# A change to a kernel

A Trainium2 kernel in raw Bass. Each change is traced through the code before it is run; then its result is given, and at the end why.

## The inputs

From the reference program:

~~~python
kernel_name = 'mk_gnn_preln_d4_gnn_r64_2df694'
~~~

The reference program's inputs, by name, type and shape:

~~~text
x: float32 [50000, 128]
src: int32 [12500]
dst: int32 [12500]
edge_attr_128: float32 [12500, 128]
L0_gnn_W: float32 [128, 128]
L0_gnn_att_src: float32 [4, 32]
L0_gnn_att_dst: float32 [4, 32]
L0_gnn_bias: float32 [128]
L1_gnn_u: float32 [32, 128]
L1_gnn_W1: float32 [256, 128]
L1_gnn_b1: float32 [128]
L1_gnn_W2: float32 [128, 128]
L1_gnn_b2: float32 [128]
L2_gnn_W: float32 [128, 128]
L2_gnn_b: float32 [128]
L3_gnn_W1: float32 [128, 256]
L3_gnn_att_src1: float32 [4, 64]
L3_gnn_att_dst1: float32 [4, 64]
L3_gnn_bias1: float32 [256]
L3_gnn_W2: float32 [256, 128]
L3_gnn_att_src2: float32 [1, 128]
L3_gnn_att_dst2: float32 [1, 128]
L3_gnn_bias2: float32 [128]
~~~

## The kernel

This version passes the check below. Parts that the changes do not touch are left out, as marked.

~~~python
from contextlib import ExitStack
import concourse.bass as bass
from concourse import mybir
F32 = mybir.dt.float32
I32 = mybir.dt.int32
ALU = mybir.AluOpType
ACT = mybir.ActivationFunctionType
AX = mybir.AxisListType.X
P = 128
D = 128
TG = 4
NS = 4
# ... lines 13 to 16 left out
def past(eng, sem, value):
    if isinstance(value, int) and value <= 0:
        return
    eng.wait_ge(sem, value)
class Chain:
    def __init__(self, eng, sem):
        self.eng, self.sem, self.base, self.n, self.before, self.per_body, self.i = eng, sem, 0, 0, 0, None, None
    def body(self, i):
        if isinstance(i, int) and i == 0:
            self.before = self.base = self.n
        elif isinstance(i, int) and self.i == i - 1:
            self.base = self.base + self.n
        else:
            self.per_body = self.per_body or self.n
            self.base = self.before + i * self.per_body
        self.n, self.i = 0, i if isinstance(i, int) else None
    def add(self, ins):
        ins.then_inc(self.sem, 1)
        self.n += 1
        return self.n
    def upto(self, n):
# ... lines 38 to 66 stand in the diff
    chain.upto(last)
    alone(chain.eng)
    for j in range(tiles):
        last = chain.eng.bn_aggr(mv[:, j, :], stats[:, j, :])
    return last
def layer_rstd(chain, mv, ve, rs, half):
# ... lines 73 to 79 stand in the diff
                                       ALU.subtract, ALU.mult)
    return last
def layer_shift(eng, nm, mv, rs):
    return eng.scalar_tensor_tensor(out=nm[:, :], in0=mv[:, :, 0], scalar=-1.0, in1=rs[:, :],
                                    op0=ALU.mult, op1=ALU.mult)
def norm_rows(act, out, x, rs, nm):
    for j in range(TG):
        last = act.activation(out[:, j, :], x[:, j, :], ACT.Relu, bias=nm[:, j:j + 1], scale=rs[:, j:j + 1])
    return last
def leaky_relu(dve, out, z):
    return dve.scalar_tensor_tensor(out=out, in0=z, scalar=SLOPE, in1=z, op0=ALU.mult, op1=ALU.max)
class Net:
    pass
def load_weights(nc, ctx, a):
    w = Net()
    def sb(name, shape, dt=F32):
        return ctx.enter_context(nc.sbuf_tensor(name, shape, dt))
    H0 = a["L0_gnn_att_src"].shape[0]
    H3 = a["L3_gnn_att_src1"].shape[0]
    C3 = a["L3_gnn_W1"].shape[1] // P
    w.H0, w.H3, w.C3 = H0, H3, C3
    w.w0 = sb("w0", [P, D + 2 * H0])
    w.w1x = sb("w1x", [P, D])
    w.w1e = sb("w1e", [P, D])
    w.w1b = sb("w1b", [P, D])
    w.w2 = sb("w2", [P, D])
    w.w2raw = sb("w2raw", [P, D])
    w.w3 = sb("w3", [P, C3 * P + 2 * H3])
    w.w4 = sb("w4", [P, C3, D + 2])
    w.b0 = sb("b0", [P, D])
    w.b1 = sb("b1", [P, 1])
    w.b1b = sb("b1b", [P, D])
    w.b2 = sb("b2", [P, D])
    w.b3 = sb("b3", [P, C3])
    w.b3row = sb("b3row", [P, C3 * P])
# ... lines 115 to 121 stand in the diff
        prod = tmp.enter_context(nc.sbuf_tensor("prod", [P, 8, C3 * P], F32))
        w2t = tmp.enter_context(nc.psum_tensor("w2t", [P, D], F32))
        loaded = tmp.enter_context(nc.semaphore("weights_loaded"))
        ident_step = tmp.enter_context(nc.semaphore("ident_step"))
        prod_ready = tmp.enter_context(nc.semaphore("prod_ready"))
        w2_turned = tmp.enter_context(nc.semaphore("w2_turned"))
        block = tmp.enter_context(nc.Block())
        def rows(ap):
            return ap.rearrange("(a n) -> a n", a=1).to_broadcast([P, ap.shape[0]])
        loads = [
            (w.w0[:, 0:D], a["L0_gnn_W"]), (w.w1x[:, :], a["L1_gnn_W1"][0:D, :]),
            (w.w1e[:, :], a["L1_gnn_W1"][D:2 * D, :]), (w.w1b[:, :], a["L1_gnn_W2"]),
            (w.w2raw[:, :], a["L2_gnn_W"]), (w.w3[:, 0:C3 * P], a["L3_gnn_W1"]),
# ... lines 135 to 144 left out
        def _(sp):
            for dst, src in loads:
                sp.dma_start(dst, src).then_inc(loaded, 16)
        @block.gpsimd
        def _(pool):
            pool.memset(w.half[:, :], -0.5)
            pool.memset(w.ones[:, :], 1.0)
            pool.memset(w.ident[:, :], 0.0).then_inc(ident_step, 1)
            pool.wait_ge(ident_step, 1)
            pool.affine_select(out=w.ident[:, :], in_=w.ident[:, :], compare_op=ALU.not_equal, fill=1.0,
                               base=0, pattern=[[-1, P]], channel_multiplier=1).then_inc(ident_step, 1)
        @block.tensor
        def _(pe):
            pe.wait_ge(ident_step, 2)
            pe.wait_ge(loaded, 16 * len(loads))
            pe.transpose(w2t[:, :], w.w2raw[:, :], w.ident[:, :]).then_inc(w2_turned, 1)
        @block.vector
        def _(dve):
# ... lines 163 to 170 left out
            for n, (weight, row, heads, out) in enumerate(folds):
                width = weight.shape[1]
                dve.tensor_tensor(prod[:, n, 0:width], weight, row, ALU.mult).then_inc(prod_ready, 1)
# ... lines 174 to 180 left out
def dense_pass(nc, w, x_dram, tables, out_dram):
    t2_dram, t3_dram, t4_dram = tables
    N = x_dram.shape[0]
# ... lines 184 to 188 left out
    with ExitStack() as ctx:
        def sb(name, shape, dt=F32):
            return [ctx.enter_context(nc.sbuf_tensor(f"d_{name}{s}", shape, dt)) for s in range(NS)]
        def pb(name, shape):
            return [ctx.enter_context(nc.psum_tensor(f"d_{name}{s}", shape, F32)) for s in range(NS)]
        def sem(name):
            return ctx.enter_context(nc.semaphore("d_" + name))
# ... lines 196 to 204 left out
        H = sb("h", [P, TG, D])
        HT = sb("ht", [P, TG, P])
# ... lines 207 to 217 left out
        ST = [sb(f"st{k}", [P, TG, 6]) for k in range(4)]
        MV = [sb(f"mv{k}", [P, TG, 2]) for k in range(4)]
        VE = [sb(f"ve{k}", [P, TG]) for k in range(4)]
        RS = [sb(f"rs{k}", [P, TG]) for k in range(4)]
        NM = [sb(f"nm{k}", [P, TG]) for k in range(4)]
        PA = pb("pa", [P, TG, 2 * D])
        PT = [banks(pa)[:, 0] for pa in PA]
        PB = [banks(pa)[:, 1] for pa in PA]
# ... lines 226 to 231 left out
        stats_ready = [sem(f"stats_ready{k}") for k in range(4)]
        rstd_ready = [sem(f"rstd_ready{k}") for k in range(4)]
        shift_ready = [sem(f"shift_ready{k}") for k in range(4)]
        h_ready = [sem(f"h_ready{k}") for k in range(4)]
        turned = [sem(f"turned{k}") for k in range(4)]
        ht_ready = [sem(f"ht_ready{k}") for k in range(4)]
# ... lines 238 to 255 left out
            def load(u, s, r):
                past(sp, x1_ready, u + 1 - NS)
                sp.dma_start(X[s][:, :, :], rows(x_dram, u)).then_inc(x_loaded[s], 16)
            def store(dram, tile, ready, stored):
                def stage(u, s, r):
                    sp.wait_ge(ready, u + 1)
                    lo = skip if last_group(u) else 0
                    sp.dma_start(rows(dram, u)[lo:P], tile[s][lo:P, :, :]).then_inc(stored[s], 16)
# ... lines 264 to 273 left out
            def rstd(k):
                def stage(u, s, r):
                    pool.wait_ge(stats_ready[k], u + 1)
                    layer_rstd(chain, MV[k][s], VE[k][s][:, :], RS[k][s][:, :], w.half[:, :])\
                        .then_inc(rstd_ready[k], 1)
                return stage
# ... lines 280 to 300 left out
        def _(act):
            chain = Chain(act, None)
            def turn(k):
                def stage(u, s, r):
                    act.wait_ge(turned[k], u + 1)
                    act.activation(HT[s][:, :, :], PT[s][:, :, :], ACT.Copy).then_inc(ht_ready[k], 1)
                return stage
# ... lines 308 to 329 left out
            def g(u, s, r):
# ... lines 331 to 333 left out
                act.activation(G[s][:, :, :], PA[s][:, :, 0:D + 2], ACT.Copy).then_inc(g_ready, 1)
# ... lines 335 to 338 left out
        def _(pe):
            chain = Chain(pe, None)
            def turn(k):
                def stage(u, s, r):
                    pe.wait_ge(h_ready[k], u + 1)
                    if k == 0:
                        past(pe, g_ready, u + 1 - NS)
                    for j in range(TG):
                        last = pe.transpose(PT[s][:, j, :], H[s][:, j, :], w.ident[:, :])
                    last.then_inc(turned[k], 1)
                return stage
            def mm(k, weight, acc, done):
                def stage(u, s, r):
                    pe.wait_ge(ht_ready[k], u + 1)
                    for j in range(TG):
                        last = pe.matmul(acc[s][:, j, :], HT[s][:, j, :], weight, start=True, stop=True)
                    last.then_inc(done, 1)
                return stage
            def mm1(u, s, r):
                pe.wait_ge(ht_ready[1], u + 1)
                pe.matmul(PB[s][:, :, :], w.w1x[:, :], HT[s][:, :, :], start=True, stop=True).then_inc(mm1_done, 1)
# ... lines 360 to 364 left out
            def mm3(u, s, r):
                pe.wait_ge(ht_ready[3], u + 1)
# ... lines 367 to 383 left out
        def _(dve):
# ... lines 385 to 389 left out
            def stats(k):
                def stage(u, s, r):
                    if k == 0:
                        dve.wait_ge(x_loaded[s], 16 * (r + 1))
                    else:
                        dve.wait_ge(layer_in_ready[k], u + 1)
                    layer_stats(chain, layer_in[k][s], ST[k][s], MV[k][s], TG).then_inc(stats_ready[k], 1)
                return stage
            def shift(k):
                def stage(u, s, r):
                    dve.wait_ge(rstd_ready[k], u + 1)
                    dve.scalar_tensor_tensor(out=NM[k][s][:, :], in0=MV[k][s][:, :, 0], scalar=-1.0,
                                             in1=RS[k][s][:, :], op0=ALU.mult, op1=ALU.mult)\
                        .then_inc(shift_ready[k], 1)
                return stage
# ... lines 405 to 417 left out
            def x2(u, s, r):
# ... lines 419 to 422 left out
                dve.tensor_tensor(X2[s][:, :, :], PT[s][:, :, :], X1B[s][:, :, :], ALU.add).then_inc(x2_ready, 1)
# ... lines 424 to 432 left out
                leaky(C1T[s][:, :, :, :].rearrange("p c t n -> p (c t n)"),
                      C1Z[s][:, :, :].rearrange("p c n -> p (c n)")).then_inc(c1_ready, 1)
            def xh(u, s, r):
                dve.wait_ge(h_ready[3], u + 1)
                past(dve, out_ready, u + 1 - NS)
                dve.tensor_tensor(XH[s][:, :, :], H[s][:, :, :], X3[s][:, :, :], ALU.add).then_inc(xh_ready, 1)
            def l4(u, s, r):
                dve.wait_ge(z4_ready, u + 1)
                leaky(L4[s][:, :, :], Z4[s][:, :, :]).then_inc(l4_ready, 1)
            run_slots(dve, chain, groups, [
                (l2, 2), (stats(0), 0), (stats(3), 2), (shift(0), 0), (c1, 3), (shift(3), 2), (x2, 1),
# ... lines 444 to 461 stand in the diff
        self.sems.append(self.nc.alloc_semaphore(f"{self.name}_{name}"))
        return self.sems[-1]
    def sem2(self, name):
        return [self.sem(f"{name}{s}") for s in range(2)]
    def end(self):
        self.ctx.close()
        self.nc.clear_and_free_semaphores(self.sems)
        self.nc.all_engine_barrier(sem_only=True)
class Edges:
    pass
def run_units(eng, chain, units, body):
    def go(i, streams=(0, 1)):
        if chain:
            chain.body(i)
        body(i, streams)
    pairs = units // 2
    go(0)
    with eng.Fori(1, pairs - 1) as i:
        go(i)
    go(pairs - 1)
    if units % 2:
        go(pairs, (0,))
def load_edges(nc, ctx, w, a):
    e = Edges()
    E = a["dst"].shape[0]
    R = max(r for r in range(1, P + 1) if E % r == 0 and (E // r) % TG == 0)
    T = E // R
    assert (T // TG) >= 4
    e.R, e.T, e.units = R, T, T // TG
    def sb(name, shape, dt=F32):
        return ctx.enter_context(nc.sbuf_tensor("e_" + name, shape, dt))
    e.src = sb("src", [R, T], I32)
    e.dst = sb("dst", [R, T], I32)
# ... lines 495 to 507 left out
    ph = Phase(nc, "mask")
# ... lines 509 to 522 left out
    mats_ready, turned, eq_ready, tri_ready = (ph.sem(n) for n in ("mats_ready", "turned", "eq_ready", "tri_ready"))
    cnt_ready, cnt_carried = ph.sem("cnt_ready"), ph.sem("cnt_carried")
    dst = a["dst"].rearrange("(p t) -> p t", t=T)
    with nc.Block() as block, nc.allow_non_contiguous_dma("one index per partition"):
        @block.sync
        def _(sp):
            sp.dma_start(e.src[:, :], a["src"].rearrange("(p t) -> p t", t=T)).then_inc(loaded, 16)
            sp.dma_start(e.dst[:, :], dst).then_inc(loaded, 16)
            sp.dma_start(DX[:, 1:T + 1], dst).then_inc(loaded, 16)
            sp.wait_ge(edges_set, 1)
            sp.dma_start(DX[1:R, 0:1], dst[0:R - 1, T - 1:T]).then_inc(loaded, 16)
            sp.dma_start(DX[0:R - 1, T + 1:T + 2], dst[1:R, 0:1]).then_inc(loaded, 16)
        @block.gpsimd
        def _(pool):
# ... lines 537 to 539 left out
            pool.affine_select(out=e.carry[:, :], in_=e.carry[:, :], compare_op=ALU.is_gt, fill=0.0,
                               base=0, pattern=[[1, R]], channel_multiplier=-1).then_inc(tri_ready, 1)
            pool.affine_select(out=EF[:, :], in_=EF[:, :], compare_op=ALU.is_gt, fill=0.0,
                               base=0, pattern=[[-1, R]], channel_multiplier=1).then_inc(tri_ready, 1)
        @block.tensor
        def _(pe):
            pe.wait_ge(mats_ready, 2)
            pe.transpose(HB[:, :], HEADS[:, :], w.ident[0:R, 0:R]).then_inc(turned, 1)
            pe.transpose(TB[:, :], TAILS[:, :], w.ident[0:R, 0:R]).then_inc(turned, 1)
# ... lines 549 to 596 left out
    R, T = e.R, e.T
    ph = Phase(nc, name)
# ... lines 599 to 616 left out
        ph.sem(n) for n in ("arg_ready", "exp_ready", "tails_ready", "tails_carried", "own_ready", "own_turned"))
# ... lines 618 to 723 left out
def gather_rows(pool, chain, table, index, stage, tile, done, u):
    alone(pool)
    n = chain.add(pool.tensor_copy(stage[:, :], index[:, bass.ds(u * TG, TG)]))
    chain.upto(n)
    alone(pool)
    for j in range(TG):
        pool.indirect_dma_start(out=tile[:, j, :], out_offset=None, in_=table,
                                in_offset=bass.IndirectOffsetOnAxis(ap=stage[:, j:j + 1], axis=0)).then_inc(done, 16)
def scatter_rows(pool, chain, table, index, stage, tile, done, u):
    alone(pool)
    n = chain.add(pool.tensor_copy(stage[:, :], index[:, bass.ds(u * TG, TG)]))
    chain.upto(n)
    alone(pool)
    for j in range(TG):
# ... lines 738 to 837 stand in the diff
    return v[:, :, :, None].to_broadcast([v.shape[0], TG, ap.shape[1], d])
def heads(ap, h):
    return ap.rearrange("p t (h d) -> p t h d", h=h)
def tiles(ap, u):
    return ap[:, bass.ds(u * TG, TG)]
def sum_runs(nc, w, e, name, msg, H, sm, carried):
    R, units = e.R, e.units
    width = carried.shape[1]
    ph = Phase(nc, name)
    M = ph.sb2("m", [R, TG, width])
    RUN = ph.sb2("run", [R, TG, width])
    CS = ph.sb2("cs", [R, TG])
    PC = ph.ctx.enter_context(nc.psum_tensor(f"{name}_pc", [R, width], F32))
    step, run_ready, stored, tail_done = (ph.sem(n) for n in ("dve_step", "run_ready", "stored", "tail_done"))
    last_run = RUN[(units - 1) % 2][:, TG - 1, :]
    with nc.Block() as block:
        @block.vector
        def _(dve):
            chain = Chain(dve, step)
            chain.add(dve.memset(RUN[1][:, TG - 1, :], 0.0))
            def body(i, streams):
                for s in streams:
# ... lines 860 to 866 left out
                    for j in range(TG):
                        chain.upto(n)
                        before = RUN[s][:, j - 1, :] if j else RUN[1 - s][:, TG - 1, :]
# ... lines 870 to 877 left out
        def _(act):
            def body(i, streams):
                for s in streams:
                    act.wait_ge(run_ready, 2 * i + s + 1)
                    alone(act)
                    act.activation(tiles(msg, 2 * i + s), RUN[s][:, :, :], ACT.Copy).then_inc(stored, 1)
# ... lines 884 to 891 left out
def sum_layer0(nc, w, e, name, xps, xpd, edge_attr, sm, carried0, carried1):
    R, units, H = e.R, e.units, w.H0
    ph = Phase(nc, name)
    M = ph.sb2("m", [R, TG, D])
    RUN = ph.sb2("run", [R, TG, D])
# ... lines 897 to 902 left out
    ea_loaded = ph.sem2("ea_loaded")
    step, run_ready, er_ready, er_stored, a_ready, b_ready, sum_ready, tail_done = (
        ph.sem(n) for n in ("dve_step", "run_ready", "er_ready", "er_stored", "a_ready", "b_ready", "sum_ready",
                            "tail_done"))
    ea = edge_attr.rearrange("(p t) d -> p t d", p=R)
    odd = (units - 1) % 2
    with nc.Block() as block:
        @block.sync
        def _(sp):
            def body(i, streams):
                for s in streams:
                    u = 2 * i + s
                    past(sp, er_ready, u - 1)
                    sp.dma_start(EA[s][:, :, :], ea[:, bass.ds(u * TG, TG), :]).then_inc(ea_loaded[s], 16)
            run_units(sp, None, units, body)
        @block.gpsimd
        def _(pool):
            def body(i, streams):
# ... lines 921 to 932 left out
        def _(act):
            def body(i, streams):
                for s in streams:
                    u = 2 * i + s
                    act.wait_ge(er_ready, u + 1)
                    act.wait_ge(b_ready, u + 1)
                    alone(act)
                    act.activation(tiles(xpd, u), ER[s][:, :, :], ACT.Copy).then_inc(er_stored, 1)
# ... lines 941 to 951 left out
        def _(dve):
# ... lines 953 to 955 left out
            def body(i, streams):
                for s in streams:
# ... lines 958 to 966 left out
                    for j in range(TG):
                        chain.upto(n)
                        for run, new in ((RUN, M), (ER, EA)):
                            before = run[s][:, j - 1, :] if j else run[1 - s][:, TG - 1, :]
# ... lines 971 to 978 left out
                for s in streams:
# ... lines 980 to 983 left out
                    dve.tensor_tensor(tiles(xps, u), A[s][:, :, :], B[s][:, :, :], ALU.add).then_inc(sum_ready, 1)
            run_units(dve, chain, units, body)
    ph.end()
def destination_moves(sp, units, dram, tile_in, loaded, load_after, tile_out=None, ready=None, kept=None, lag=0):
    def load(u, s, r):
        if load_after is not None:
            past(sp, load_after, u + 1 - NS)
        if tile_out is tile_in and tile_out is not None:
            past(sp, kept[s], 16 * r)
        sp.dma_start(tile_in[s][:, :, :], tiles(dram, u)).then_inc(loaded[s], 16)
    def keep(u, s, r):
        sp.wait_ge(ready, u + 1)
        sp.dma_start(tiles(dram, u), tile_out[s][:, :, :]).then_inc(kept[s], 16)
    run_slots(sp, None, units, [(load, -1)] + ([(keep, lag)] if ready is not None else []))
    if ready is not None:
        for s in range(NS):
            sp.wait_ge(kept[s], 16 * len(range(s, units, NS)))
def add_carried(dve, chain, out, run, carried, lead, lead_at, u):
    alone(dve)
    n = chain.add(dve.tensor_copy(lead_at[:, :], tiles(lead, u)))
    chain.upto(n)
    for j in range(TG):
        alone(dve)
        last = dve.scalar_tensor_tensor(out=out[:, j, :], in0=carried[:, :], scalar=lead_at[:, j:j + 1],
                                        in1=run[:, bass.ds(u * TG + j, 1), :].rearrange("p a n -> p (a n)"),
                                        op0=ALU.mult, op1=ALU.add)
    return last
def bias_rows(pe, w, R, out, bias):
# ... lines 1012 to 1019 stand in the diff
    X, Z0, X1, AG, HN = (ph.sbs(n, [R, TG, D]) for n in ("x", "z0", "x1", "ag", "h"))
    X2 = ph.sbs("x2", [R, TG, D])
    HT, AT = (ph.sbs(n, [P, TG, P]) for n in ("ht", "at"))
    IDX, LEAD = ph.sbs("idx", [R, TG], I32), ph.sbs("lead", [R, TG])
    ST, MV, VE, RS, NM = (ph.sbs(n, [R, TG] + d) for n, d in (
        ("st", [6]), ("mv", [2]), ("ve", []), ("rs", []), ("nm", [])))
    PH, PG = (ph.pbs(n, [P, TG, P]) for n in ("ph", "pg"))
    scattered, loaded, kept = ph.stream_sems("scattered"), ph.stream_sems("loaded"), ph.stream_sems("kept")
    pool_step, dve_step = ph.sem("pool_step"), ph.sem("dve_step")
    (z0a_ready, z0_ready, y0_ready, ag_ready, s0_ready, x1_ready, stats_ready, rstd_ready, shift_ready, h_ready,
     turned, ht_ready, mm1_done, z1_ready, mm1b_done, x2_ready) = (ph.sem(n) for n in (
         "z0a_ready", "z0_ready", "y0_ready", "ag_ready", "s0_ready", "x1_ready", "stats_ready",
         "rstd_ready", "shift_ready", "h_ready", "turned", "ht_ready", "mm1_done", "z1_ready", "mm1b_done",
         "x2_ready"))
    with nc.Block() as block:
# ... lines 1035 to 1038 left out
        def _(pool):
            chain = Chain(pool, pool_step)
            def rstd(u, s, r):
                pool.wait_ge(stats_ready, u + 1)
                layer_rstd(chain, MV[s], VE[s][:, :], RS[s][:, :], w.half[0:R, :]).then_inc(rstd_ready, 1)
# ... lines 1044 to 1050 left out
        def _(act):
# ... lines 1052 to 1056 left out
            def norm(u, s, r):
                act.wait_ge(shift_ready, u + 1)
                past(act, turned, u + 1 - NS)
                norm_rows(act, HN[s], X1[s], RS[s], NM[s]).then_inc(h_ready, 1)
            def turn(u, s, r):
                act.wait_ge(turned, u + 1)
                act.activation(HT[s][:, :, 0:R], PH[s][:, :, 0:R], ACT.Copy)
                act.activation(AT[s][:, :, 0:R], PG[s][:, :, 0:R], ACT.Copy).then_inc(ht_ready, 1)
            def z1(u, s, r):
                act.wait_ge(mm1_done, u + 1)
                act.activation(HT[s][:, :, 0:R], PH[s][:, :, 0:R], ACT.Relu, bias=w.b1[:, 0:1]).then_inc(z1_ready, 1)
            run_slots(act, None, units, [(norm, 2), (turn, 2), (s0, 0), (z1, 2)])
        @block.tensor
        def _(pe):
            def turn(u, s, r):
# ... lines 1072 to 1075 left out
                pe.wait_ge(h_ready, u + 1)
                for j in range(TG):
                    last = pe.transpose(PH[s][:, j, 0:R], HN[s][:, j, :], w.ident[0:R, 0:R])
                last.then_inc(turned, 1)
            def mm1(u, s, r):
                pe.wait_ge(ht_ready, u + 1)
# ... lines 1082 to 1092 left out
        def _(dve):
# ... lines 1094 to 1119 left out
            def stats(u, s, r):
                dve.wait_ge(x1_ready, u + 1)
                layer_stats(chain, X1[s], ST[s], MV[s], TG).then_inc(stats_ready, 1)
            def shift(u, s, r):
                dve.wait_ge(rstd_ready, u + 1)
                layer_shift(dve, NM[s], MV[s], RS[s]).then_inc(shift_ready, 1)
# ... lines 1126 to 1131 left out
def gather_norm(nc, w, e, name, table, out, carried):
    R, units = e.R, e.units
    ph = Phase(nc, name)
    XG, HN, HR, RUN = (ph.sb2(n, [R, TG, D]) for n in ("xg", "h", "hr", "run"))
    IDX = ph.sb2("idx", [R, TG], I32)
    CS = ph.sb2("cs", [R, TG])
    ST, MV, VE, RS = ph.sb2("st", [R, TG, 6]), ph.sb2("mv", [R, TG, 2]), ph.sb2("ve", [R, TG]), ph.sb2("rs", [R, TG])
    PC = ph.ctx.enter_context(nc.psum_tensor(f"{name}_pc", [R, D], F32))
    gathered = ph.sem2("gathered")
    pool_step, dve_step, stats_ready, rstd_ready, h_ready, hr_ready, run_ready, stored, tail_done = (
        ph.sem(n) for n in ("pool_step", "dve_step", "stats_ready", "rstd_ready", "h_ready", "hr_ready", "run_ready",
                            "stored", "tail_done"))
# ... lines 1144 to 1147 left out
            def gather(i, s):
                gather_rows(pool, chain, table, e.src, IDX[s], XG[s], gathered[s], 2 * i + s)
# ... lines 1150 to 1210 left out
def layer2(nc, w, e, name, run, carried, table):
    R, units = e.R, e.units
    ph = Phase(nc, name)
    X, HN, T, X3 = (ph.sbs(n, [R, TG, D]) for n in ("x", "h", "t", "x3"))
    HT = ph.sbs("ht", [P, TG, P])
    IDX, LEAD = ph.sbs("idx", [R, TG], I32), ph.sbs("lead", [R, TG])
    ST, MV, VE, RS, NM = (ph.sbs(n, [R, TG] + d) for n, d in (
        ("st", [6]), ("mv", [2]), ("ve", []), ("rs", []), ("nm", [])))
    PT, PB = (ph.pbs(n, [P, TG, P]) for n in ("pt", "pb"))
    scattered, loaded, kept = ph.stream_sems("scattered"), ph.stream_sems("loaded"), ph.stream_sems("kept")
    (pool_step, dve_step, carried_in, sum_ready, t_ready, z2_ready, l_ready, x3_ready, stats_ready,
     rstd_ready, shift_ready, h_ready, turned, ht_ready, mm_done) = (ph.sem(n) for n in (
         "pool_step", "dve_step", "carried_in", "sum_ready", "t_ready", "z2_ready", "l_ready", "x3_ready",
         "stats_ready", "rstd_ready", "shift_ready", "h_ready", "turned", "ht_ready", "mm_done"))
# ... lines 1225 to 1231 left out
            def rstd(u, s, r):
                pool.wait_ge(stats_ready, u + 1)
                layer_rstd(chain, MV[s], VE[s][:, :], RS[s][:, :], w.half[0:R, :]).then_inc(rstd_ready, 1)
# ... lines 1235 to 1242 left out
            def norm(u, s, r):
                act.wait_ge(shift_ready, u + 1)
                past(act, t_ready, u + 1 - NS)
                norm_rows(act, HN[s], X[s], RS[s], NM[s]).then_inc(h_ready, 1)
            def turn(u, s, r):
                act.wait_ge(turned, u + 1)
                act.activation(HT[s][:, :, 0:R], PT[s][:, :, 0:R], ACT.Copy).then_inc(ht_ready, 1)
# ... lines 1250 to 1257 left out
            def turn(u, s, r):
                pe.wait_ge(t_ready, u + 1)
                past(pe, ht_ready, u + 1 - NS)
                for j in range(TG):
                    last = pe.transpose(PT[s][:, j, 0:R], T[s][:, j, :], w.ident[0:R, 0:R])
                last.then_inc(turned, 1)
            def mm(u, s, r):
                pe.wait_ge(ht_ready, u + 1)
                past(pe, z2_ready, u + 1 - NS)
                bias_rows(pe, w, R, PB[s][0:R, :, 0:D], w.b2)
                for j in range(TG):
                    last = pe.matmul(PB[s][0:R, j, 0:D], HT[s][:, j, 0:R], w.w2[:, :], start=False, stop=j == TG - 1)
                last.then_inc(mm_done, 1)
# ... lines 1271 to 1274 left out
            def stats(u, s, r):
                dve.wait_ge(loaded[s], 16 * (r + 1))
                layer_stats(chain, X[s], ST[s], MV[s], TG).then_inc(stats_ready, 1)
# ... lines 1278 to 1280 left out
            def shift(u, s, r):
                dve.wait_ge(rstd_ready, u + 1)
                layer_shift(dve, NM[s], MV[s], RS[s]).then_inc(shift_ready, 1)
# ... lines 1284 to 1300 left out
def layer3_first(nc, w, e, name, run, own, sm, carried, table):
    R, units, H, C3 = e.R, e.units, w.H3, w.C3
    W3 = C3 * P
    ph = Phase(nc, name)
    X, HN = (ph.sbs(n, [R, TG, D]) for n in ("x", "h"))
    V, SELF = (ph.sbs(n, [R, TG, W3]) for n in ("v", "self"))
    G = ph.sbs("g", [R, TG, D + 2])
    VT = ph.sbs("vt", [P, C3, TG, P])
    HT = [vt[:, 0] for vt in VT]
    IDX, LEAD = ph.sbs("idx", [R, TG], I32), ph.sbs("lead", [R, TG])
    ST, MV, VE, RS, NM = (ph.sbs(n, [R, TG] + d) for n, d in (
        ("st", [6]), ("mv", [2]), ("ve", []), ("rs", []), ("nm", [])))
    PA = ph.pbs("pa", [P, TG, W3])
    scattered, loaded, kept = ph.stream_sems("scattered"), ph.stream_sems("loaded"), ph.stream_sems("kept")
# ... lines 1315 to 1321 left out
    with nc.Block() as block:
# ... lines 1323 to 1328 left out
            def rstd(u, s, r):
                pool.wait_ge(stats_ready, u + 1)
                layer_rstd(chain, MV[s], VE[s][:, :], RS[s][:, :], w.half[0:R, :]).then_inc(rstd_ready, 1)
# ... lines 1332 to 1342 left out
            def norm(u, s, r):
                act.wait_ge(shift_ready, u + 1)
                past(act, turned, u + 1 - NS)
                past(act, xh_ready, u + 1 - NS)
                norm_rows(act, HN[s], X[s], RS[s], NM[s]).then_inc(h_ready, 1)
            def turn(u, s, r):
                act.wait_ge(turned, u + 1)
                act.activation(HT[s][:, :, 0:R], halves(PA[s])[:, 0, :, 0:R], ACT.Copy).then_inc(ht_ready, 1)
# ... lines 1351 to 1366 left out
            def turn(u, s, r):
                pe.wait_ge(h_ready, u + 1)
                past(pe, g_ready, u + 1 - NS)
                for j in range(TG):
                    last = pe.transpose(halves(PA[s])[:, 0, j, 0:R], HN[s][:, j, :], w.ident[0:R, 0:R])
                last.then_inc(turned, 1)
# ... lines 1373 to 1397 left out
        def _(dve):
            chain = Chain(dve, dve_step)
            def stats(u, s, r):
                dve.wait_ge(loaded[s], 16 * (r + 1))
                layer_stats(chain, X[s], ST[s], MV[s], TG).then_inc(stats_ready, 1)
            def shift(u, s, r):
                dve.wait_ge(rstd_ready, u + 1)
                layer_shift(dve, NM[s], MV[s], RS[s]).then_inc(shift_ready, 1)
            def edge_part(u, s, r):
# ... lines 1407 to 1410 left out
                dve.tensor_tensor(heads(V[s][:, :, :], H), heads(V[s][:, :, :], H),
                                  per_head(sm.rd, u, W3 // H), ALU.mult).then_inc(v_ready, 1)
            def own_part(u, s, r):
                dve.wait_ge(mm_done, u + 1)
                alone(dve)
                dve.tensor_tensor(heads(SELF[s][:, :, :], H), heads(PA[s][0:R, :, :], H),
                                  per_head(sm.ws, u, W3 // H), ALU.mult).then_inc(self_ready, 1)
# ... lines 1418 to 1423 left out
def gather_last(nc, w, e, name, table, out):
    R, units = e.R, e.units
    ph = Phase(nc, name)
    XG = ph.sb2("xg", [R, TG, D + 2])
    IDX = ph.sb2("idx", [R, TG], I32)
    gathered = ph.sem2("gathered")
    pool_step, stored = ph.sem("pool_step"), ph.sem("stored")
    with nc.Block() as block:
        @block.gpsimd
        def _(pool):
            chain = Chain(pool, pool_step)
            def body(i, streams):
                for s in streams:
                    u = 2 * i + s
                    past(pool, stored, u - 1)
                    gather_rows(pool, chain, table, e.src, IDX[s], XG[s], gathered[s], u)
            run_units(pool, chain, units, body)
        @block.scalar
        def _(act):
            def body(i, streams):
                for s in streams:
                    act.wait_ge(gathered[s], 16 * TG * (i + 1))
                    alone(act)
                    act.activation(tiles(out, 2 * i + s), XG[s][:, :, :], ACT.Copy).then_inc(stored, 1)
            run_units(act, None, units, body)
    ph.end()
def layer3_second(nc, w, e, name, run, own, sm, carried, out_dram):
    R, units = e.R, e.units
    ph = Phase(nc, name)
    X, V, SELF, Y, OUT = (ph.sbs(n, [R, TG, D]) for n in ("x", "v", "self", "y", "out"))
    IDX, LEAD = ph.sbs("idx", [R, TG], I32), ph.sbs("lead", [R, TG])
    scattered, loaded = ph.stream_sems("scattered"), ph.stream_sems("loaded")
    pool_step, dve_step, carried_in, v_ready, self_ready, y_ready, l_ready, out_ready = (
        ph.sem(n) for n in ("pool_step", "dve_step", "carried_in", "v_ready", "self_ready", "y_ready", "l_ready",
                            "out_ready"))
# ... lines 1459 to 1501 left out
class Weights:
    def __init__(self, nc, ctx, name, e, H):
        self.w, self.ws, self.rd, self.lrd = (
            ctx.enter_context(nc.sbuf_tensor(f"{name}_{n}", [e.R, H, e.T], F32)) for n in ("w", "ws", "rd", "lrd"))
def sparse_pass(nc, ctx, w, a, tables, out_dram):
    t2, t3, t4 = tables
    e = load_edges(nc, ctx, w, a)
    R, T = e.R, e.T
    e.x = nc.dram_tensor("dst_rows", (R, T, D), F32).ap()
    H0, H3, W3 = w.H0, w.H3, w.C3 * P
    ns = D + H0
    big = ctx.enter_context(nc.sbuf_tensor("big", [R, T, max(ns + D + 2 * H0, W3 + H3, 2 * (D + 2))], F32))
    al = ctx.enter_context(nc.sbuf_tensor("al", [R, T, 2 * H3], F32))
    c0 = ctx.enter_context(nc.sbuf_tensor("c0", [R, D], F32))
    c1 = ctx.enter_context(nc.sbuf_tensor("c1", [R, D], F32))
    c3 = ctx.enter_context(nc.sbuf_tensor("c3", [R, W3], F32))
# ... lines 1518 to 1524 stand in the diff
    layers01(nc, w, e, "l01", src0[:, :, 0:D], dst0[:, :, 0:D], sm4, c0, c1, t2)
# ... lines 1526 to 1533 stand in the diff
    layer3_first(nc, w, e, "l3", src3[:, :, 0:W3], own, sm4, c3, t4)
    src4 = big[:, :, D + 2:2 * (D + 2)]
    gather_last(nc, w, e, "g4", t4, src4)
    edge_softmax(nc, w, e, "q4", 1, src4[:, :, D:D + 1], own[:, :, D:D + 1], own[:, :, D + 1:D + 2], 0.0, sm1, True)
    sum_runs(nc, w, e, "s4", src4[:, :, 0:D], 1, sm1, c0)
    layer3_second(nc, w, e, "l4", src4[:, :, 0:D], own, sm1, c0, out_dram)
class sm4_as:
    def __init__(self, sm, H):
        self.w, self.ws, self.rd, self.lrd = (t[:, 0:H, :] for t in (sm.w, sm.ws, sm.rd, sm.lrd))
def gnn_kernel(nc, a, out):
    N = a["x"].shape[0]
    with ExitStack() as ctx:
        t2 = nc.dram_tensor("t2", (N, D), F32).ap()
        t3 = nc.dram_tensor("t3", (N, D), F32).ap()
        t4 = nc.dram_tensor("t4", (N, D + 2), F32).ap()
# ... lines 1549 to 1570 left out
~~~

## The check

Each version is built for the chip and then run in the instruction-level simulator with its race detector on. The run must end, and the outputs must be finite and agree with the reference within bounds. A version can fail by a data race, a semaphore race, a deadlock, NaN or inf, wrong values, a read of memory that it has not written, or a refusal by the build. The simulator fills memory that was never written with NaN and refuses most reads of bytes that still belong to an earlier tile.

## Change 1, to the kernel above

~~~diff
--- before.py
+++ after.py
@@ -38,29 +38,29 @@
         self.eng.wait_ge(self.sem, self.base + n)
 def alone(eng):
     eng.nop(nofuse=True)
-def run_slots(eng, chain, units, order):
+def run_slots(eng, chain, units, order, ns=NS):
     lags = [lag for _, lag in order]
     chain = chain or Chain(eng, None)
     def slot(i, c):
         for stage, lag in order:
-            u, r = NS * i + (c - lag), i + (c - lag) // NS
+            u, r = ns * i + (c - lag), i + (c - lag) // ns
             if not (isinstance(u, int) and not 0 <= u < units):
-                stage(u, (c - lag) % NS, r)
-    peeled = 1 - (-max(lags) // NS) if max(lags) > 0 else 1
-    assert units // NS > peeled and min(lags) >= -(units % NS)
-    for n in range(min(lags), NS * peeled):
+                stage(u, (c - lag) % ns, r)
+    peeled = 1 - (-max(lags) // ns) if max(lags) > 0 else 1
+    assert units // ns > peeled and min(lags) >= -(units % ns)
+    for n in range(min(lags), ns * peeled):
         before = chain.n
-        slot(n // NS, n % NS)
-    per_body = NS * (chain.n - before)
+        slot(n // ns, n % ns)
+    per_body = ns * (chain.n - before)
     ahead = chain.n
-    with eng.Fori(peeled, units // NS) as i:
+    with eng.Fori(peeled, units // ns) as i:
         chain.base, chain.n = ahead + (i - peeled) * per_body, 0
-        for c in range(NS):
+        for c in range(ns):
             slot(i, c)
         assert chain.n == per_body
-    chain.base, chain.n = ahead + (units // NS - peeled) * per_body, 0
-    for n in range(units // NS * NS, units + max(lags)):
-        slot(n // NS, n % NS)
+    chain.base, chain.n = ahead + (units // ns - peeled) * per_body, 0
+    for n in range(units // ns * ns, units + max(lags)):
+        slot(n // ns, n % ns)
 def layer_stats(chain, x, stats, mv, tiles):
     for j in range(tiles):
         last = chain.add(chain.eng.bn_stats(stats[:, j, :], x[:, j, :]))
@@ -73,7 +73,7 @@
     alone(chain.eng)
     n = chain.add(chain.eng.tensor_scalar(ve, mv[:, :, 1], EPS, None, ALU.add))
     chain.upto(n)
-    return chain.eng.tensor_tensor(rs, ve, half, ALU.pow)
+    return chain.eng.tensor_tensor(rs, ve, half[:, 0:ve.shape[1]], ALU.pow)
 def layer_norm(chain, x, mv, rs, h, tiles):
     for j in range(tiles):
         last = chain.eng.tensor_scalar(h[:, j, :], x[:, j, :], mv[:, j, 0:1], rs[:, j:j + 1],
@@ -115,7 +115,7 @@
     w.b4 = sb("b4", [P, D])
     w.ident = sb("ident", [P, P])
     w.ones = sb("ones", [1, P])
-    w.half = sb("half", [P, TG])
+    w.half = sb("half", [P, 2 * TG])
     with ExitStack() as tmp:
         att = [tmp.enter_context(nc.sbuf_tensor(f"att{k}", [P, n], F32))
                for k, n in enumerate((D, D, C3 * P, C3 * P, D, D))]
@@ -444,18 +444,19 @@
                 (stats(2), 1), (z0, 0), (y0, 0), (shift(2), 1), (x1, 0), (stats(1), 0), (xh, 2), (l4, 3),
                 (shift(1), 0), (z2, 1)])
 class Phase:
-    def __init__(self, nc, name):
+    def __init__(self, nc, name, ns=NS):
+        self.ns = ns
         self.nc, self.name, self.ctx, self.sems = nc, name, ExitStack(), []
     def sb(self, name, shape, dt=F32):
         return self.ctx.enter_context(self.nc.sbuf_tensor(f"{self.name}_{name}", shape, dt))
     def sb2(self, name, shape, dt=F32):
         return [self.sb(f"{name}{s}", shape, dt) for s in range(2)]
     def sbs(self, name, shape, dt=F32):
-        return [self.sb(f"{name}{s}", shape, dt) for s in range(NS)]
+        return [self.sb(f"{name}{s}", shape, dt) for s in range(self.ns)]
     def pbs(self, name, shape):
-        return [self.ctx.enter_context(self.nc.psum_tensor(f"{self.name}_{name}{s}", shape, F32)) for s in range(NS)]
+        return [self.ctx.enter_context(self.nc.psum_tensor(f"{self.name}_{name}{s}", shape, F32)) for s in range(self.ns)]
     def stream_sems(self, name):
-        return [self.sem(f"{name}{s}") for s in range(NS)]
+        return [self.sem(f"{name}{s}") for s in range(self.ns)]
     def pb2(self, name, shape):
         return [self.ctx.enter_context(self.nc.psum_tensor(f"{self.name}_{name}{s}", shape, F32)) for s in range(2)]
     def sem(self, name):
@@ -738,100 +739,115 @@
         pool.indirect_dma_start(out=table, out_offset=bass.IndirectOffsetOnAxis(ap=stage[:, j:j + 1], axis=0),
                                 in_=tile[:, j, :], in_offset=None, bounds_check=table.shape[0] - 1,
                                 oob_is_err=False).then_inc(done, 16)
-def project_ends(nc, w, e, name, source_table, keep_dst, weight, widths, outs):
+def project_ends(nc, w, e, name, source_table, keep_dst, weight, main, att, lags):
     R, units = e.R, e.units
-    ph = Phase(nc, name)
-    XG = ph.sb2("xg", [R, TG, D])
-    IDX = ph.sb2("idx", [R, TG], I32)
-    H = ph.sb2("h", [R, TG, D])
-    HT = ph.sb2("ht", [P, TG, P])
-    ST = ph.sb2("st", [R, TG, 6])
-    MV = ph.sb2("mv", [R, TG, 2])
-    VE = ph.sb2("ve", [R, TG])
-    RS = ph.sb2("rs", [R, TG])
-    PT = ph.pb2("pt", [P, TG, P])
-    wide = [512 if x > 256 else 256 if x > 128 else 128 for x in widths]
-    PW = [ph.ctx.enter_context(nc.psum_tensor(f"{name}_pw{s}", [R, TG, wide[s]], F32)) for s in range(2)]
-    gathered = ph.sem2("gathered")
-    kept = ph.sem("kept")
+    ns = 3
+    ph = Phase(nc, name, ns)
+    XG, H = (ph.sbs(n, [R, 2, TG, D]) for n in ("xg", "h"))
+    IDX = ph.sbs("idx", [R, 2, TG], I32)
+    HT = ph.sbs("ht", [P, 2, TG, P])
+    ST, MV, VE, RS = (ph.sbs(n, [R, 2 * TG] + d) for n, d in (("st", [6]), ("mv", [2]), ("ve", []), ("rs", [])))
+    NM = ph.sbs("nm", [R, TG])
+    PT = ph.pbs("pt", [P, 2, TG, P])
+    PATT = ph.ctx.enter_context(nc.psum_tensor(f"{name}_patt", [R, ns, len(att), TG, 8], F32))
+    gathered_src, gathered_dst = ph.stream_sems("gathered_src"), ph.stream_sems("gathered_dst")
+    kept = ph.stream_sems("kept")
     pool_step, dve_step = ph.sem("pool_step"), ph.sem("dve_step")
-    stats_ready, rstd_ready, h_ready, turned, ht_ready, mm_done, saved = (
-        ph.sem(n) for n in ("stats_ready", "rstd_ready", "h_ready", "turned", "ht_ready", "mm_done", "saved"))
-    index = [e.src, e.dst]
-    gathers = (0, 1) if keep_dst else (0,)
+    stats_ready, rstd_ready, shift_ready, src_ready, dst_ready, turned, ht_ready, mm_done, saved = (
+        ph.sem(n) for n in ("stats_ready", "rstd_ready", "shift_ready", "src_ready", "dst_ready", "turned",
+                            "ht_ready", "mm_done", "saved"))
+    def product(s, side, columns):
+        if columns.stop - columns.start == D:
+            return PT[s][0:R, side]
+        return PT[s][0:R].rearrange("p b t n -> p (b t n)").rearrange("p (t n) -> p t n", t=TG)
     with nc.Block() as block:
         @block.sync
         def _(sp):
-            def body(i, streams):
-                if keep_dst:
-                    sp.wait_ge(gathered[1], 16 * TG * (i + 1))
-                    sp.dma_start(tiles(e.x, i), XG[1][:, :, :]).then_inc(kept, 16)
-                else:
-                    past(sp, h_ready, 2 * i)
-                    sp.dma_start(XG[1][:, :, :], tiles(e.x, i)).then_inc(gathered[1], 16)
-            run_units(sp, None, 2 * units, body)
+            def keep(u, s, r):
+                sp.wait_ge(gathered_dst[s], 16 * TG * (r + 1))
+                sp.dma_start(tiles(e.x, u), XG[s][:, 1]).then_inc(kept[s], 16)
+            def load(u, s, r):
+                past(sp, dst_ready, u + 1 - ns)
+                sp.dma_start(XG[s][:, 1], tiles(e.x, u)).then_inc(gathered_dst[s], 16)
+            run_slots(sp, None, units, [(keep, 1)] if keep_dst else [(load, -1)], ns)
             if keep_dst:
-                sp.wait_ge(kept, 16 * units)
+                wait_streams(sp, kept, units, 16)
         @block.gpsimd
         def _(pool):
             chain = Chain(pool, pool_step)
-            def gather(i, s):
-                gather_rows(pool, chain, source_table, index[s], IDX[s], XG[s], gathered[s], i)
-            for s in gathers:
-                gather(0, s)
-            def body(i, streams):
-                for s in streams:
-                    u = 2 * i + s
-                    pool.wait_ge(stats_ready, u + 1)
-                    layer_rstd(chain, MV[s], VE[s][:, :], RS[s][:, :], w.half[0:R, :]).then_inc(rstd_ready, 1)
-                    if s in gathers and not (isinstance(i, int) and i == units - 1):
-                        pool.wait_ge(h_ready, u + 1)
-                        if s == 1:
-                            pool.wait_ge(kept, 16 * (i + 1))
-                        gather(i + 1, s)
-            run_units(pool, chain, 2 * units, body)
+            def gather_src(u, s, r):
+                past(pool, src_ready, u + 1 - ns)
+                gather_rows(pool, chain, source_table, e.src, IDX[s][:, 0], XG[s][:, 0], gathered_src[s], u)
+            def gather_dst(u, s, r):
+                past(pool, dst_ready, u + 1 - ns)
+                past(pool, kept[s], 16 * r)
+                gather_rows(pool, chain, source_table, e.dst, IDX[s][:, 1], XG[s][:, 1], gathered_dst[s], u)
+            def rstd(u, s, r):
+                pool.wait_ge(stats_ready, u + 1)
+                layer_rstd(chain, MV[s], VE[s][:, :], RS[s][:, :], w.half[0:R, :]).then_inc(rstd_ready, 1)
+            run_slots(pool, chain, units, [(gather_src, 0)] + ([(gather_dst, 0)] if keep_dst else [])
+                      + [(rstd, lags["rstd"])], ns)
         @block.scalar
         def _(act):
-            def body(i, streams):
-                for s in streams:
-                    act.wait_ge(turned, 2 * i + s + 1)
-                    act.activation(HT[s][:, :, 0:R], PT[s][:, :, 0:R], ACT.Relu).then_inc(ht_ready, 1)
-                for s in streams:
-                    act.wait_ge(mm_done, 2 * i + s + 1)
-                    alone(act)
-                    act.activation(outs[s][:, bass.ds(i * TG, TG), :], PW[s][:, :, 0:widths[s]], ACT.Copy)\
-                        .then_inc(saved, 1)
-            run_units(act, None, 2 * units, body)
+            def norm(u, s, r):
+                act.wait_ge(shift_ready, u + 1)
+                past(act, turned, u + 1 - ns)
+                norm_rows(act, H[s][:, 0], XG[s][:, 0], RS[s], NM[s]).then_inc(src_ready, 1)
+            def turn(u, s, r):
+                act.wait_ge(turned, u + 1)
+                for side in (0, 1):
+                    last = act.activation(HT[s][:, side, :, 0:R], PT[s][:, side, :, 0:R], ACT.Relu)
+                last.then_inc(ht_ready, 1)
+            def save(u, s, r):
+                act.wait_ge(mm_done, u + 1)
+                alone(act)
+                for side, columns, out in main:
+                    act.activation(out[:, bass.ds(u * TG, TG), :], product(s, side, columns), ACT.Copy)
+                for k, (side, columns, out) in enumerate(att):
+                    last = act.activation(out[:, bass.ds(u * TG, TG), :],
+                                          PATT[:, s, k, :, 0:columns.stop - columns.start], ACT.Copy)
+                last.then_inc(saved, 1)
+            run_slots(act, None, units, [(turn, lags["ht"]), (norm, lags["norm"]), (save, lags["save"])], ns)
         @block.tensor
         def _(pe):
-            def body(i, streams):
-                for s in streams:
-                    pe.wait_ge(h_ready, 2 * i + s + 1)
+            def turn(u, s, r):
+                pe.wait_ge(src_ready, u + 1)
+                pe.wait_ge(dst_ready, u + 1)
+                past(pe, saved, u + 1 - ns)
+                for side in (0, 1):
                     for j in range(TG):
-                        last = pe.transpose(PT[s][:, j, 0:R], H[s][:, j, :], w.ident[0:R, 0:R])
-                    last.then_inc(turned, 1)
-                for s in streams:
-                    u = 2 * i + s
-                    pe.wait_ge(ht_ready, u + 1)
-                    past(pe, saved, u - 1)
+                        last = pe.transpose(PT[s][:, side, j, 0:R], H[s][:, side, j, :], w.ident[0:R, 0:R])
+                last.then_inc(turned, 1)
+            def mm(u, s, r):
+                pe.wait_ge(ht_ready, u + 1)
+                for side, columns, out in main:
                     for j in range(TG):
-                        last = pe.matmul(PW[s][:, j, 0:widths[s]], HT[s][:, j, 0:R], weight[s], start=True, stop=True)
-                    last.then_inc(mm_done, 1)
-            run_units(pe, None, 2 * units, body)
+                        pe.matmul(product(s, side, columns)[:, j, :], HT[s][:, side, j, 0:R], weight[:, columns],
+                                  start=True, stop=True)
+                for k, (side, columns, out) in enumerate(att):
+                    for j in range(TG):
+                        last = pe.matmul(PATT[:, s, k, j, 0:columns.stop - columns.start], HT[s][:, side, j, 0:R],
+                                         weight[:, columns], start=True, stop=True)
+                last.then_inc(mm_done, 1)
+            run_slots(pe, None, units, [(mm, lags["mm"]), (turn, lags["norm"])], ns)
         @block.vector
         def _(dve):
             chain = Chain(dve, dve_step)
-            def body(i, streams):
-                for s in streams:
-                    u = 2 * i + s
-                    dve.wait_ge(gathered[s], (16 * TG if s in gathers else 16) * (i + 1))
-                    layer_stats(chain, XG[s], ST[s], MV[s], TG).then_inc(stats_ready, 1)
-                for s in streams:
-                    u = 2 * i + s
-                    dve.wait_ge(rstd_ready, u + 1)
-                    past(dve, turned, u - 1)
-                    layer_norm(chain, XG[s], MV[s], RS[s], H[s], TG).then_inc(h_ready, 1)
-            run_units(dve, chain, 2 * units, body)
+            def stats(u, s, r):
+                dve.wait_ge(gathered_src[s], 16 * TG * (r + 1))
+                dve.wait_ge(gathered_dst[s], (16 * TG if keep_dst else 16) * (r + 1))
+                alone(dve)
+                layer_stats(chain, XG[s][:, :, :, :].rearrange("p b t n -> p (b t) n"), ST[s], MV[s], 2 * TG)\
+                    .then_inc(stats_ready, 1)
+            def shift(u, s, r):
+                dve.wait_ge(rstd_ready, u + 1)
+                layer_shift(dve, NM[s], MV[s][:, 0:TG], RS[s][:, 0:TG]).then_inc(shift_ready, 1)
+            def norm(u, s, r):
+                dve.wait_ge(rstd_ready, u + 1)
+                past(dve, turned, u + 1 - ns)
+                layer_norm(chain, XG[s][:, 1], MV[s][:, TG:2 * TG], RS[s][:, TG:2 * TG], H[s][:, 1], TG)\
+                    .then_inc(dst_ready, 1)
+            run_slots(dve, chain, units, [(shift, lags["norm"]), (norm, lags["norm"]), (stats, 1)], ns)
     ph.end()
 def per_head(ap, u, d):
     v = ap[:, :, bass.ds(u * TG, TG)].rearrange("p h t -> p t h")
@@ -1012,8 +1028,8 @@
     pe.matmul(out, w.ones[0:1, 0:R], bias[0:1, None, :].to_broadcast([1, out.shape[1], bias.shape[1]]),
               start=True, stop=False)
 def wait_streams(eng, sems, units, each):
-    for s in range(NS):
-        eng.wait_ge(sems[s], each * len(range(s, units, NS)))
+    for s, sem in enumerate(sems):
+        eng.wait_ge(sem, each * len(range(s, units, len(sems))))
 def layers01(nc, w, e, name, out0, agg1, sm, carried0, carried1, table):
     R, units, H = e.R, e.units, w.H0
     ph = Phase(nc, name)
@@ -1518,7 +1534,11 @@
     sm4 = Weights(nc, ctx, "sm4", e, max(H0, H3))
     sm1 = sm4_as(sm4, 1)
     src0, dst0 = big[:, :, 0:ns], big[:, :, ns:ns + D + 2 * H0]
-    project_ends(nc, w, e, "p0", a["x"], True, (w.w0[:, 0:ns], w.w0[:, :]), (ns, D + 2 * H0), (src0, dst0))
+    project_ends(nc, w, e, "p0", a["x"], True, w.w0,
+                 [(0, slice(0, D), src0[:, :, 0:D]), (1, slice(0, D), dst0[:, :, 0:D])],
+                 [(0, slice(D, D + H0), src0[:, :, D:D + H0]),
+                  (1, slice(D, D + 2 * H0), dst0[:, :, D:D + 2 * H0])],
+                 dict(rstd=1, norm=2, ht=3, mm=3, save=3))
     edge_softmax(nc, w, e, "q0", H0, src0[:, :, D:D + H0], dst0[:, :, D:D + H0], dst0[:, :, D + H0:D + 2 * H0],
                  1e-16, sm4, False)
     sum_layer0(nc, w, e, "s0", src0[:, :, 0:D], dst0[:, :, 0:D], a["edge_attr_128"], sm4, c0, c1)
@@ -1526,8 +1546,10 @@
     gather_norm(nc, w, e, "g2", t2, big[:, :, 0:D], c0)
     layer2(nc, w, e, "l2", big[:, :, 0:D], c0, t3)
     src3 = big[:, :, 0:W3 + H3]
-    project_ends(nc, w, e, "p3", t3, False, (w.w3[:, 0:W3 + H3], w.w3[:, W3:W3 + 2 * H3]),
-                 (W3 + H3, 2 * H3), (src3, al[:, :, :]))
+    project_ends(nc, w, e, "p3", t3, False, w.w3,
+                 [(0, slice(0, W3), src3[:, :, 0:W3])],
+                 [(0, slice(W3, W3 + H3), src3[:, :, W3:W3 + H3]), (1, slice(W3, W3 + 2 * H3), al[:, :, :])],
+                 dict(rstd=1, norm=2, ht=3, mm=4, save=5))
     edge_softmax(nc, w, e, "q3", H3, src3[:, :, W3:W3 + H3], al[:, :, 0:H3], al[:, :, H3:2 * H3], 0.0, sm4, True)
     sum_runs(nc, w, e, "s3", src3[:, :, 0:W3], H3, sm4, c3)
     own = big[:, :, 0:D + 2]
~~~

### Trace

1. The diff, in order.
 - `run_slots` takes `ns`, and every `NS` in it becomes `ns`.
 - `layer_rstd` slices `half` to `ve.shape[1]`, and `w.half` grows from `TG` to `2 * TG` columns.
 - `Phase` takes `ns`, used by `sbs`, `pbs` and `stream_sems`.
 - `project_ends` is rewritten: three slots, both ends of an edge in one unit, `PT` reused for the main product, and one `PATT` for the attention columns of all slots. New semaphores are `src_ready`, `dst_ready`, `shift_ready`, and `gathered_src`, `gathered_dst` and `kept` per slot.
 - `wait_streams` uses `len(sems)`.
 - Two calls pass `main`, `att` and `lags`. p0 has rstd 1, norm 2, ht 3, mm 3, save 3. p3 has rstd 1, norm 2, ht 3, mm 4, save 5.

2. `run_slots` with ns = 3. For p3's act, `max(lags)` = 5, so `peeled = 1 - (-5 // 3)` = 3, and unit 3 is the oldest that `save` meets at slot 8. At i = 3, c = 0, `save` has u = 4, s = (0-5) % 3 = 1, r = 3 + (-5 // 3) = 1, and 4 = 3*1 + 1 agrees. The load at lag -1 starts at n = -1: slot(-1, 2) gives u = 0, s = 0, r = 0. Its assert needs `units % 3 >= 1`. This trace does not settle that assert. Callers without `ns` keep 4.

3. `half`: `pool.memset(w.half[:, :], -0.5)` fills all 8 columns. In `project_ends`, VE and RS are [R, 8], matching `half[:, 0:8]`; callers with VE of [R, 4] get four columns. Legal and written.

4. Does a gather overwrite rows still in use? `gather_src(u)` does `past(pool, src_ready, u + 1 - ns)`, so unit u-3's act norm is finished. That norm followed shift, rstd and stats of u-3, so the stats read is over too. `gather_dst(u)` waits for `dst_ready` at u-2 and for `kept[s]` at 16*r. For u = 3: r = 1, kept[0] = 16, the store of unit 0. Counts on `gathered_src[s]` go 64, 128, ..., matched by `16 * TG * (r + 1)`, with no next round in flight before the previous was consumed. In p3 the load gives 16 per round, and the conditional in `stats` matches. IDX halves are rewritten under the same waits.

5. RS, NM, MV, H. `rstd(u+3)` on Pool comes after Pool's own `gather_src(u+3)` had seen act's norm of u, so act's reads of RS[s] are over. DVE's reads of RS[s] precede `stats(u+3)` on its FIFO queue. `shift(u+3)` writes NM[s] after `rstd_ready`, which carries the same order. H[s][:, 0] and H[s][:, 1] are both rewritten only behind `past(..., turned, u + 1 - ns)`. `nm` is -mean*rs, so act's Relu(x*rs+nm) is the normalized row; the second Relu in `turn` changes nothing, and the dst half gets its only Relu there.

6. Deadlock? In p3, PE slot v+2 runs mm(v-2), then turn(v). turn(v) needs norm(v) and save(v-3), both in act slot v+2. That save needs mm(v-3) from PE slot v+1, which needs ht(v-3) from act slot v. act's turn(v) comes in act slot v+3. Every arrow points to an earlier slot or an earlier stage. p0 closes likewise: turn(c-3), norm(c-2), save(c-3) against mm(c-3), turn(c-2).

7. PSUM space. PT is 2*4*128*4 = 4096 bytes per slot, two banks, so six in all. PATT is 3*2*4*8*4 = 768 bytes per partition, one bank. Seven banks of eight. Each output fits a bank: for p3 with W3 = 256, `product` puts t = 0, 1 in the first and t = 2, 3 in the second. The main matmuls overwrite PT only after `ht_ready`, and the next transposes wait for `saved`. All matmuls are complete with start and stop set, so cleared bits of the shared bank lose no partial sum.

8. SBUF. XG and H take 8 KiB per slot and HT 4 KiB, about 37 KiB. `layer3_first` already holds more: V and SELF 32 KiB, VT 16 KiB, X and HN 16 KiB, G 8 KiB. Space closes.

9. PATT holds three slots in one bank on the same partitions 0:R. The Trainium skill's PSUM page states that a TensorE write and a ScalarE read on one bank and quadrant collide even at disjoint columns, and that the hardware does not stall. Question: can mm(u) write PATT while act saves another unit?
 - p0: mm(u) waits `ht_ready` u+1, from act turn(u) in act slot u+3. save(u-1) is in act slot u+2. ScalarE is strict FIFO, so it is over before mm(u). save(u) waits for mm(u), and mm(u+1) waits for ht(u+1), which follows save(u). They alternate; closed for p0.
 - p3: the lags differ. Take u = 10. PE slot 14 runs mm(10), then turn(12). Act slot 14 runs turn(11), norm(12), save(9).

10. Waits ahead of mm(10): `ht_ready` 11, met in act slot 13, and PE's own previous stage turn(11). That one waits src_ready 12 (act slot 13), dst_ready 12 and `saved` 11 + 1 - 3 = 9, units 0 to 8. So save(8) is ordered before mm(10). save(9) would need `saved` 10, first awaited by turn(12), which comes after mm(10).
 In the other direction, save(9) waits `mm_done` 10, units 0 to 9; act's earlier turn(11) waits `turned` 12, and PE issues turn(11) before mm(10). norm(12) waits `shift_ready` 13 and `turned` 10. None of these is reached through mm(10).

11. So mm(10), writing `PATT[:, 1, k, j, ...]`, and save(9), reading `PATT[:, 0, k, :, ...]`, have no order either way. The bytes are disjoint; bank and quadrants are the same. Both are released by turn(11) on PE: PE goes on to four main and eight small matmuls, while act does two copies, four norms and the main copy, then PATT. Whether the times really meet depends on how late shift(12) comes, but no wait separates them. The pattern repeats for every middle unit of p3. PT itself is safe, since its slots own separate banks.

12. Remaining places: `wait_streams` with three sems counts `range(s, units, 3)` and fits `kept`; its callers with four are unchanged. Weight columns agree with the removed calls, including W3 to W3 + 2*H3 for `al`.

13. Weighing: dataflow, counts, space and the queue cycles close. The one ordering fault is p3's shared PATT bank, possible on some schedules and certain to be unordered by semaphores. The unchecked `units % 3` is a smaller risk. The forecast is a data race in the form of a PSUM bank conflict, with a pass remaining if the check judges bytes alone or the two accesses never meet in time.

Verdict before the run: it fails with a data race (chance of passing: 46 in 100).

### Result

The version failed with a data race.

~~~text
PsumBankConflict: PSUM bank conflict (core 0): Activation READ(p3_patt) and the earlier PE WRITE(p3_patt) both use PSUM bank 6, partitions 0-31, and nothing orders them: the earlier instruction is PE instruction #5086 and engine Activation is only synchronized with PE instructions through #5074.
Prior Instruction I-10013 :  PE Matmult out=[dt.float32@p3_patt_set+120:[[192, 125], [1, 8]]] in=[dt.float32@w3_set+256:[[264, 128], [1, 8]], dt.float32@p3_ht1_set+896:[[1024, 128], [1, 125]]] start_tensor_calc=True stop_tensor_calc=True tile_size=(128, 128) tile_position=(0, 0)  update:S[p3_mm_done]++1
Current Instruction I-9729 : ACT Activation out=[dt.float32@big_set+256:[[26800, 125], [268, 4], [1, 4]]] in=[dt.float32@p3_patt_set:[[192, 125], [8, 4], [1, 4]], 0, 1, 0] func=ActivationFunctionType.Copy 
~~~

## Trying a fix

Steps 9 to 11 found it. `p3_patt_set+120` is slot 1, k 1, j 3, so the write is the last matmul of `mm(1)`; the read at offset 0 and `big_set+256` is `save(0)`. Bank 6 holds `PATT` for all three slots, and p3's `mm=4, save=5` leaves the pair unordered.

~~~diff
--- before.py
+++ after.py
@@ -825,4 +825,5 @@
                         pe.matmul(product(s, side, columns)[:, j, :], HT[s][:, side, j, 0:R], weight[:, columns],
                                   start=True, stop=True)
+                past(pe, saved, u)
                 for k, (side, columns, out) in enumerate(att):
                     for j in range(TG):
~~~

`past(pe, saved, u)` puts `save(u-1)` before every `PATT` write of `mm(u)`, and `save(u)` already waits for `mm_done`, so PE and act alternate on the bank. The new risk is a deadlock: in p3, `save(u-1)` sits behind act's `turn(u+1)` and `norm(u+2)`, which need only PE work issued before `mm(u)`. Bank space is unchanged. A later phase or an unseen line may still hide a second fault. Chance of passing: 86 in 100.

The patched version passed the check.

The run confirms that one wait, `past(pe, saved, u)`, is enough for the check; the patched version was not run on a chip. It cures the fault. In p3 PE's next stage, `turn(u+2)`, already waited for the same count of `saved`, so the patch only moves that wait ahead of the attention matmuls of `mm(u)`. It gives up only the overlap of the attention matmuls of `mm(u)` with act's work up to the end of `save(u-1)`. For p0 the wait is redundant, as step 9 shows.

## Why change 1 failed

The rule is the Trainium skill's PSUM page's, and the message applies it: accesses of two engines to one bank and quadrant must be ordered, whatever the bytes. Before the change, `PW` was one tensor per stream, each filling its own banks, with `past(pe, saved, u - 1)` guarding its reuse.

A chip has the hazard too: that page reports wrong data and status 1004 on overlap. Whether the times meet there is not run.

The trace in hindsight. Steps 9 to 11 decided it: the shared bank, the p3 lags, and no path between mm(u) and save(u-1). The trace used mm(10) and save(9); the message shows the same pair with u = 1.

Step 2 left `units % 3` open. The message closes it: 26800 / 268 = 100 tiles, hence 25 units, remainder 1. The doubt in step 13, whether the check judges bytes alone, is settled: it judges the bank. The message names no second fault, and the patched version passed.

To carry over. When several pipeline slots are packed into one PSUM tensor, work out which slots share a bank and a quadrant, and then look for an order, by waits and queue order, between every access of one engine there and every access of another engine, reads and writes alike. Here the pair was one slot's TensorE write and another slot's ScalarE read. Do this for every set of lags, since the p0 lags happened to order what the p3 lags did not.
